# A change to a kernel

A Trainium2 kernel in raw Bass. Each change is traced through the code before it is run; then its result is given, and at the end why.

## The inputs

From the reference program:

~~~python
kernel_name = 'mk_xattn_seq_d1_seqx_r4_086c36'
~~~

The reference program's inputs, by name, type and shape:

~~~text
x: float32 [8, 256, 256]
ctx_1024: float32 [8, 77, 256]
L0_xattn_wq: float32 [256, 256]
L0_xattn_bq: float32 [256]
L0_xattn_wk: float32 [256, 256]
L0_xattn_bk: float32 [256]
L0_xattn_wv: float32 [256, 256]
L0_xattn_bv: float32 [256]
L0_xattn_wo: float32 [256, 256]
L0_xattn_bo: float32 [256]
L0_xattn_ln1_g: float32 [256]
L0_xattn_ln1_b: float32 [256]
L0_xattn_ln2_g: float32 [256]
L0_xattn_ln2_b: float32 [256]
L0_xattn_w1: float32 [256, 1024]
L0_xattn_b1: float32 [1024]
L0_xattn_w2: float32 [1024, 256]
L0_xattn_b2: float32 [256]
~~~

## The kernel

This version passes the check below. Parts that the changes do not touch are left out, as marked.

~~~python
import concourse.bass as bass
from concourse import mybir
from contextlib import ExitStack
def xattn_block_kernel(nc, x, ctx_in, wq, wk, wv, wo, w1, w2, columns, rows, out):
    f32, f16, i32 = mybir.dt.float32, mybir.dt.float16, mybir.dt.int32
    ALU, ACT, AX = mybir.AluOpType, mybir.ActivationFunctionType, mybir.AxisListType
    NBATCH, SQ, E = x.shape
    SK = ctx_in.shape[1]
    F = w1.shape[1]
    H = 16
    HD = E // H
    P = 128
    KT = E // P
    MT = F // P
    PAIRS = NBATCH // 2
    TOK = 2 * SQ
    TT = TOK // P
    NTOK = NBATCH * SQ
    CTOK = NBATCH * SK
    CSTART = [0, 128, 256, 384, CTOK - P]
    CTT = len(CSTART)
    CCH = CTOK // 2
    SK2 = 2 * SK
    NG = H // 2
    FILLS = [(0, 1, 2), (3, 4, 5), (6, 7)]
    NF = len(FILLS) * TT
    EPS = 1e-5
# ... lines 28 to 33 stand in the diff
        return 2 * ((pos % 2) * 4 + pos // 2) + slot % 2
    x_t = x.rearrange("b s e -> (b s) e").rearrange("(t p) e -> p t e", p=P)
    out_t = out.rearrange("b s e -> (b s) e").rearrange("(t p) e -> p t e", p=P)
    ctx_rows = ctx_in.rearrange("b s e -> (b s) e")
    stack = ExitStack()
    with stack:
        def sb(name, shape, dt):
            return stack.enter_context(nc.sbuf_tensor(name, shape, dt))
        def sem(name):
            return stack.enter_context(nc.semaphore(name))
        x_sb = sb("x_sb", [P, NTOK // P, E], f32)
# ... lines 45 to 51 left out
        c_sb = in_shared(f32, CTT * E, "p (t e) -> p t e", e=E)
        wraw = {n: in_shared(f32, KT * E, "p (c n) -> p c n", n=E) for n in ("q", "k", "v")}
# ... lines 54 to 56 left out
        wp = {n: sb(f"parts_{n}", [P, 2] + list(wraw[n].shape[1:]), f16) for n in wraw}
        cols = sb("cols", [P, 6 * KT + MT], f32)
        lng = {1: cols[:, 0:KT], 2: cols[:, 2 * KT:3 * KT]}
        lnb = {1: cols[:, KT:2 * KT], 2: cols[:, 3 * KT:4 * KT]}
        bcol = {"q": cols[:, 4 * KT:5 * KT], "k": cols[:, 5 * KT:6 * KT], "1": cols[:, 6 * KT:6 * KT + MT]}
        brows = sb("brows", [P, 3, E], f32)
        brow = {n: brows[:, j, :] for j, n in enumerate(("v", "o", "2"))}
        lnb1_rep = in_shared(f32, KT * P, "p (c n) -> p c n", n=P)
        bfull = {n: sb(f"bfull_{n}", [P, MT if n == "1" else KT], f32) for n in bcol}
        bscaled = {n: sb(f"bscaled_{n}", [P, KT], f32) for n in ("q", "k")}
        bv_full = sb("bv_full", [P, E], f32)
        bv_scaled = sb("bv_scaled", [P, E], f32)
# ... lines 69 to 73 left out
        scale_up = sb("scale_up", [P, 6], f32)
        scale_dn = sb("scale_dn", [P, 6], f32)
        sc_exp0 = sb("sc_exp0", [P, 1], f32)
        sc_exp = sb("sc_exp", [P, 1], f32)
        sc_vo = sb("sc_vo", [P, 1], f32)
        sc_12 = sb("sc_12", [P, 1], f32)
        COL = {"q": 0, "k": 1, "v": 2, "1": 3, "o": 4, "2": 5}
# ... lines 81 to 83 left out
        evenodd = sb("evenodd", [P, 2], f32)
        selector = sb("selector", [P, H], f16)
        zero = sb("zero", [P, 1], f32)
        c_hat = in_shared(f32, CTT * E, "p (t e) -> p t e", e=E)
        c_parts = in_shared(f16, CTT * E, "p (a t e) -> p a t e", a=2, e=E)
# ... lines 89 to 95 stand in the diff
        v_cur = sb("v_cur", [SK, 2, H, 32], f32)
        x_hat = sb("x_hat", [P, TT, E], f32)
        x_parts = sb("x_parts", [P, 2, TT, E], f16)
        xT = sb("xT", [P, 2, KT, TOK], f16)
        q_hi = sb("q_hi", [P, KT, TOK], f16)
        q_lo = sb("q_lo", [P, KT, TOK], f16)
        qpack = sb("qpack", [P, NG, TOK], f16)
# ... lines 103 to 120 left out
        def ln_buffers(n, w):
            small = {x: sb(f"ln{n}_{x}", [P, w], f32) for x in ("mean", "v", "h", "a", "b", "c", "y")}
            return dict(st=sb(f"ln{n}_st", [P, w, 6], f32), **small)
        ln_buf = {"rest": ln_buffers("rest", (PAIRS - 1) * TT), "2": ln_buffers("2", TT)}
        for n, w in (("c", CTT), ("1", TT)):
            ln_buf[n] = {x: t[:, 0:w] if x != "st" else t[:, 0:w, :] for x, t in ln_buf["rest"].items()}
# ... lines 127 to 134 stand in the diff
        ld_cols, ld_rows = sem("ld_cols"), sem("ld_rows")
        pool_const = sem("pool_const")
        consts_ready = sem("consts_ready")
        lnb_rep_ready = sem("lnb_rep_ready")
        ln_step = {n: sem(f"ln_step_{n}") for n in ("c", "1", "rest", "2")}
        hat_ready = {n: sem(f"hat_ready_{n}") for n in ("c", "1", "2")}
        hi_ready = {n: sem(f"hi_ready_{n}") for n in ("c", "1", "2", "o")}
        rest_ready = sem("rest_ready")
        centred = sem("centred")
        lo_ready = {n: sem(f"lo_ready_{n}") for n in ("c", "1", "2", "o")}
        cT_done, cT_hi, cT_lo = sem("cT_done"), sem("cT_hi"), sem("cT_lo")
        bias_mm = {"a": sem("bias_mm_a"), "b": sem("bias_mm_b")}
        gained = {"a": sem("gained_a_ready"), "b": sem("gained_b_ready")}
        amax_ready = {"a": sem("amax_ready_a"), "b": sem("amax_ready_b")}
        amax_shared = {"a": sem("amax_shared_a"), "b": sem("amax_shared_b")}
        scale_step = {"a": sem("scale_step_a"), "b": sem("scale_step_b")}
        scales_ready = {"a": sem("scales_ready_a"), "b": sem("scales_ready_b")}
# ... lines 152 to 159 stand in the diff
        q_done, qhi_ready, qlo_ready = sem("q_done"), sem("qhi_ready"), sem("qlo_ready")
        qpack_ready = sem("qpack_ready")
        s_done, smax_ready = sem("s_done"), sem("smax_ready")
        mhi_ready, m_ready, mT_done, mT_copied, m_rows = [sem(n) for n in (
            "mhi_ready", "m_ready", "mT_done", "mT_copied", "m_rows")]
        st_done, exp_done = sem("st_done"), sem("exp_done")
# ... lines 166 to 173 left out
        def wait(eng, s, value):
            if isinstance(value, int) and value <= 0:
                return
            eng.wait_ge(s, value)
        @block.sync
        def _(sp):
            for i, (lo, hi) in enumerate(((0, 4), (4, 5))):
                src = ctx_rows[0:4 * P, :].rearrange("(t p) e -> p t e", p=P) if i == 0 else \
                    ctx_rows[CTOK - P:CTOK, :].rearrange("(t p) e -> p t e", p=P)
                sp.dma_start(c_sb[:, lo:hi, :], src).then_inc(ld_c[i], 16)
# ... lines 184 to 205 stand in the diff
                    sp.wait_ge((qhi_ready, qlo_ready)[part], a * KT + KT)
                    for role in ((0, 2) if part == 0 else (1,)):
                        for j in range(4):
                            sp.dma_start(qpack[32 * role:32 * role + 32, 2 * j:2 * j + 2, :],
                                         src[32 * j:32 * j + 32, :, :]).then_inc(qpack_ready, 16)
            def store(f, t0, t1):
                for t in range(t0, t1):
                    sp.wait_ge(out_ready, f * TT + t + 1)
                    sp.dma_start(out_t[:, bass.ds(f * TT + t, 1), :], x1_res[:, t:t + 1, :]).then_inc(out_stored, 16)
# ... lines 215 to 224 left out
        def _(pool):
# ... lines 226 to 240 left out
            for first in (0, 16):
                const_step(pool.affine_select(out=selector[96:128, :], in_=selector[96:128, :],
                                              compare_op=ALU.not_equal, fill=SEL, base=-first,
                                              pattern=[[-1, H]], channel_multiplier=1))
# ... lines 245 to 260 stand in the diff
                    .then_inc(vcur_ready, 1)
                pool.wait_ge(ld_rows, 16)
                pool.wait_ge(vcur_ready, a + 1)
                wait(pool, x1_ready, a * TT)
                pool.tensor_tensor(x_res[:, :, :], x_sb[:, bass.ds(a * TT, TT), :],
                                   brow["o"][:, None, :].broadcast_to([P, TT, E]), ALU.add).then_inc(xres_ready, 1)
                pool.wait_ge(xres_ready, a + 1)
            def x1_with_bias(a):
                pool.wait_ge(x1_ready, a * TT + TT)
                wait(pool, out_stored, a * TT * 16)
                pool.tensor_tensor(x1_res[:, :, :], x1[:, :, :],
                                   brow["2"][:, None, :].broadcast_to([P, TT, E]), ALU.add).then_inc(x1res_ready, 1)
                pool.wait_ge(x1res_ready, a + 1)
            def normalise_x(a):
                pool.wait_ge(hi_ready["1"], a)
                pool.wait_ge(lo_ready["1"], a)
# ... lines 277 to 283 stand in the diff
                pool.wait_ge(hat_ready["1"], a + 1)
                pool.wait_ge(xT_done, 2 * a)
                pool.tensor_tensor(x_parts[:, 0], x_hat[:, :, :], zero[:, :, None].broadcast_to([P, TT, E]), ALU.add)\
                    .then_inc(hi_ready["1"], 1)
                pool.wait_ge(hi_ready["1"], a + 1)
# ... lines 289 to 307 stand in the diff
        def _(act):
            def hi_part(n, a, src, dst):
                act.wait_ge(hat_ready[n], a + 1)
                act.activation(dst[:, 0], src[:, :, :], ACT.Copy).then_inc(hi_ready[n], 1)
            act.dma_start(cols[:, :], columns).then_inc(ld_cols, 16)
            act.dma_start(brows[:, :, :], rows.partition_broadcast(P)).then_inc(ld_rows, 16)
            act.wait_ge(pool_const, CONSTS)
# ... lines 315 to 342 stand in the diff
                    .then_inc(whi_ready[n], 1)
            def exps(a, s0, s1):
                for s in range(s0, s1):
                    act.wait_ge(st_done, a * NG + s + 1)
                    b0 = 2 * (s % 2)
                    act.activation(probs[:, 2 * s:2 * s + 2, :], bank[0:SK, b0:b0 + 2, :], ACT.Exp,
                                   scale=sc_exp[0:SK, :]).then_inc(exp_done, 1)
# ... lines 350 to 365 left out
            def gelus(f, m0, m1):
                for m in range(m0, m1):
                    act.wait_ge(f1_done, f * MT + m + 1)
                    if m >= 2:
                        act.wait_ge(glo_ready, f * MT + m - 1)
                    act.activation(g_full[:, m % 2, :], bank[:, 6 + m % 2, :], ACT.Gelu,
                                   bias=bfull["1"][:, m:m + 1], scale=scale_dn[:, 3:4]).then_inc(gelu_done, 1)
                    act.wait_ge(gelu_done, f * MT + m + 1)
                    act.activation(g_hi[:, m, :], g_full[:, m % 2, :], ACT.Copy, scale=scale_up[:, 3:4])\
                        .then_inc(ghi_ready, 1)
            def pair(a, mlp=True, nxt=True):
                if mlp:
# ... lines 378 to 383 stand in the diff
                if nxt:
                    queries_hi(a + 1, 1)
                exps(a, 3, 6)
                copy_o(a, 0)
                exps(a, 6, 8)
                for g in range(1, 4):
# ... lines 390 to 403 stand in the diff
            pair(PAIRS - 1, nxt=False)
            mlp_front(PAIRS - 1)
            gelus(PAIRS - 1, 0, MT)
        @block.vector
        def _(dve):
            def row_stats(n, t, src):
                dve.bn_stats(ln_buf[n]["st"][:, t, :], src).then_inc(ln_step[n], 1)
            def inv_std(n, a, tiles, between=None):
                b = ln_buf[n]
                steps = tiles + 10 + 3 * NEWTON
                at = a * steps
# ... lines 415 to 432 left out
                dve.tensor_scalar(vec("mean"), vec("a"), 0.5, None, ALU.mult).then_inc(ln_step[n], 1)
# ... lines 434 to 443 left out
                for _ in range(NEWTON):
                    results(1)
                    dve.tensor_tensor(vec("a"), vec("y"), vec("y"), ALU.mult).then_inc(ln_step[n], 1)
                    results(1)
                    dve.tensor_tensor(vec("b"), vec("a"), vec("c"), ALU.mult).then_inc(ln_step[n], 1)
                    results(1)
                    dve.scalar_tensor_tensor(vec("y"), vec("b"), 1.5, vec("y"), ALU.add, ALU.mult)\
                        .then_inc(ln_step[n], 1)
                results(0)
                assert k == steps and not between, (k, steps, between)
            def normalised(n, t, src, hat):
# ... lines 455 to 464 stand in the diff
            def lo_part(n, a, src, dst):
                dve.wait_ge(hi_ready[n], a + 1)
                dve.tensor_tensor(dst[:, 1], src[:, :, :], dst[:, 0], ALU.subtract).then_inc(lo_ready[n], 1)
            def gain(n, g, group):
                dve.wait_ge(bias_mm[group], 1)
                for c in range(KT):
                    dve.tensor_scalar(wraw[n][:, c, :], wraw[n][:, c, :], lng[g][:, c:c + 1], None, ALU.mult)\
                        .then_inc(gained[group], 1)
            def magnitude(col, group, src, axis):
                dve.tensor_reduce(amax[group][:, col:col + 1], src, axis, ALU.max, apply_absolute_value=True)\
                    .then_inc(amax_ready[group], 1)
            def scales(group, lo, hi, pairs):
                s, m = scale_step[group], amax_all[group]
                dve.wait_ge(amax_shared[group], 1)
                if group == "a":
                    dve.tensor_tensor(mag[:, 0:3], m[:, 0:3], m[:, 3:6], ALU.max).then_inc(s, 1)
                    k = 1
                else:
                    dve.tensor_tensor(mag[:, 3:4], m[:, 0:1], m[:, 3:4], ALU.max).then_inc(s, 1)
                    dve.tensor_copy(mag[:, 4:6], m[:, 1:3]).then_inc(s, 1)
                    k = 2
                dve.wait_ge(s, k)
                dve.tensor_scalar(pow2[:, lo:hi], mag[:, lo:hi], 1e-30, None, ALU.max).then_inc(s, 1)
                dve.wait_ge(s, k + 1)
                dve.tensor_scalar(inv[:, lo:hi].bitcast(i32), pow2[:, lo:hi].bitcast(i32), 0x7F800000, None,
                                  ALU.bitwise_and).then_inc(s, 1)
                dve.wait_ge(s, k + 2)
                dve.tensor_scalar(scale_dn[:, lo:hi], inv[:, lo:hi], 1.0 / 16, None, ALU.mult).then_inc(s, 1)
                dve.wait_ge(s, k + 3)
                dve.reciprocal(scale_up[:, lo:hi], scale_dn[:, lo:hi]).then_inc(s, 1)
                dve.wait_ge(s, k + 4)
            def weight_lo(n, src):
                dve.wait_ge(whi_ready[n], 1)
                dve.scalar_tensor_tensor(wp[n][:, 1].rearrange("p c n -> p (c n)"),
                                         src.rearrange("p c n -> p (c n)"), scale_up[:, COL[n]:COL[n] + 1],
                                         wp[n][:, 0].rearrange("p c n -> p (c n)"),
                                         ALU.mult, ALU.subtract).then_inc(wlo_ready[n], 1)
            dve.wait_ge(ld_cols, 16)
# ... lines 503 to 564 stand in the diff
                    t, groups = fill // len(FILLS), FILLS[fill % len(FILLS)]
                    dve.wait_ge(s_done, a * NF + fill + 1)
                    s0, s1 = 2 * groups[0], 2 * groups[-1] + 2
                    dve.tensor_reduce(smax[:, t, s0:s1],
                                      bank[:, fill % 4, 0:(s1 - s0) * SK].rearrange("p (h k) -> p h k", k=SK),
                                      AX.X, ALU.max).then_inc(smax_ready, 1)
# ... lines 571 to 628 left out
            def mlp_front(f):
                dve.wait_ge(yT_done, 2 * f + 2)
                dve.tensor_copy(yT[:, :, :, SQ:2 * SQ], transposed(1)).then_inc(yT_second, 1)
            def gelu_lo(f, m):
                dve.wait_ge(ghi_ready, f * MT + m + 1)
                dve.scalar_tensor_tensor(g_lo[:, m, :], g_full[:, m % 2, :], scale_up[:, 3:4], g_hi[:, m, :],
                                         ALU.mult, ALU.subtract).then_inc(glo_ready, 1)
            def outputs(f, t):
                if t == 0:
                    dve.wait_ge(x1res_ready, f + 1)
# ... lines 639 to 684 stand in the diff
                mlp_front(f)
                maxima(a, *range(7))
# ... lines 687 to 698 left out
                if nxt:
                    copy_xT(a + 1)
                gelu_lo(f, 7)
                if nxt:
# ... lines 703 to 708 stand in the diff
                pair(i + 1)
            pair(PAIRS - 1, nxt=False)
            mlp_front(PAIRS - 1)
            for m in range(MT):
                gelu_lo(PAIRS - 1, m)
            for t in range(TT):
                outputs(PAIRS - 1, t)
        @block.tensor
        def _(pe):
            def split_product(dst, lhs, rhs, tiles):
                terms = [(c, a, b) for c in range(tiles) for a, b in ((0, 0), (0, 1), (1, 0))]
                for n, (c, a, b) in enumerate(terms):
                    mm = pe.matmul(dst, lhs(a, c), rhs(b, c), start=(n == 0), stop=(n == len(terms) - 1))
                return mm
            pe.wait_ge(lnb_rep_ready, 1)
            for n in ("k", "v", "q"):
                pe.wait_ge(ld_w[n], 16)
# ... lines 726 to 741 stand in the diff
                for part in range(2):
                    for c in range(KT):
                        at = (part * KT + c) * P
                        tr = pe.transpose(half16(t % 4)[:, at:at + P], c_parts[:, part, t, c * P:(c + 1) * P],
# ... lines 746 to 765 stand in the diff
                        pe.wait_ge(hi, a * tiles + t % tiles + 1)
                        pe.wait_ge(lo, a * tiles + t % tiles + 1)
# ... lines 768 to 788 stand in the diff
                        pe.wait_ge(smax_ready, a * NF + fill - 3)
                    for u, g in enumerate(groups):
                        mm = pe.matmul(bank[:, fill % 4, u * SK2:(u + 1) * SK2], qpack[0:96, g, t * P:(t + 1) * P],
                                       k_cur[0:96, 2 * g:2 * g + 2, kb:kb + SK], start=True, stop=True)
                    mm.then_inc(s_done, 1)
            def max_transposed(a):
                pe.wait_ge(m_ready, a + 1)
                for t in range(TT):
                    tr = pe.transpose(half16(4)[0:32, t * P:(t + 1) * P],
                                      m_parts[:, t, :, :].rearrange("p a h -> p (a h)"), ident16[:, :])
                tr.then_inc(mT_done, 1)
            def scores_t(a, s):
# ... lines 801 to 806 left out
                for u in range(2):
                    for b in range(2):
                        mm = pe.matmul(bank[0:SK, 2 * (s % 2) + u, b * SQ:(b + 1) * SQ],
# ... lines 810 to 845 left out
            def hidden(f, m):
                if m >= 2:
                    pe.wait_ge(gelu_done, f * MT + m - 1)
                split_product(bank[:, 6 + m % 2, :], lambda part, k: wp["1"][:, part, k, m * P:(m + 1) * P],
                              lambda part, k: yT[:, part, k, :], KT).then_inc(f1_done, 1)
            def mlp_out(f, t):
                if t == 0:
                    pe.wait_ge(gelu_done, f * MT + MT)
                    pe.wait_ge(glo_ready, f * MT + MT)
                if t >= 2:
                    pe.wait_ge(out_ready, f * TT + t - 1)
# ... lines 857 to 874 stand in the diff
                    mlp_front(f)
                    hidden(f, 0)
                scores(a, 4, 5, 6)
                if mlp:
                    hidden(f, 1)
                scores(a, 7, 8, 9)
                if mlp:
# ... lines 882 to 911 left out
                transpose_parts(o_parts, hi_ready["o"], lo_ready["o"], a, TT, onT_done)
                output_projection(a)
                if mlp:
                    mlp_out(f, 2)
                    mlp_out(f, 3)
                if nxt:
# ... lines 918 to 923 stand in the diff
            pe.wait_ge(wlo_ready["2"], 1)
            with pe.Fori(0, PAIRS - 2) as i:
                pair(i + 1)
            pair(PAIRS - 1, nxt=False)
            mlp_front(PAIRS - 1)
            for m in range(MT):
                hidden(PAIRS - 1, m)
# ... lines 931 to 951 left out
~~~

## The check

Each version is built for the chip and then run in the instruction-level simulator with its race detector on. The run must end, and the outputs must be finite and agree with the reference within bounds. A version can fail by a data race, a semaphore race, a deadlock, NaN or inf, wrong values, a read of memory that it has not written, or a refusal by the build. The simulator fills memory that was never written with NaN and refuses most reads of bytes that still belong to an earlier tile. The race detector takes semaphore waits and drains, with what follows from them, as order. Queue order serves between TensorE's matmuls and transposes, except in the row-tile case below; on another engine it does not order a compute instruction's write after an earlier compute instruction's read, whatever the distance. It also counts as data races, when nothing orders them, two engines on one PSUM bank and 32-partition quadrant, reads included; two matmuls from different row tiles of one tiling mode into one bank and quadrant; and two Pool instructions in which different Q7 cores both read or both write the same 16 partitions, the cores being counted from each operand's start partition. A wait on an engine's compute instruction covers its earlier compute instructions. Most reads of SBUF or PSUM bytes last written under another tensor's name are refused, padding included.

## Change 1, to the kernel above

~~~diff
--- before.py
+++ after.py
@@ -28,6 +28,7 @@
     SEL = 32768.0
     RSQRT_SEED = float(0x5F3759DF)
     NEWTON = 3
+    K_BANKS = (6, 7, 4, 5)
     CONSTS = 13
     def head_of(slot):
         pos = slot // 2
@@ -89,7 +90,7 @@
         cT = in_shared(f16, KT * CTOK, "p (a k n) -> p a k n", a=2, k=KT)
         k_hi = in_shared(f16, KT * CTOK // 2, "p (k n) -> p k n", k=KT)
         k_lo = in_shared(f16, KT * CTOK // 2, "p (k n) -> p k n", k=KT)
-        pack = sb("pack", [P, H, CTOK], f16)
+        pack = sb("pack", [P, NG, CTOK], f16)
         kpack = pack[0:96, :, :]
         v_all = sb("v_all", [SK, NBATCH, E], f32)
         k_cur = sb("k_cur", [P, H, SK2], f16)
@@ -127,8 +128,8 @@
         bank = stack.enter_context(nc.psum_tensor("bank", [P, 8, 512], f32))
         def half16(b):
             return bank[:, b, :].bitcast(f16)
-        def transposed(half):
-            return half16(4 + half).rearrange("p (a k n) -> p a k n", a=2, k=KT)
+        def transposed(half, first=4):
+            return half16(first + half).rearrange("p (a k n) -> p a k n", a=2, k=KT)
         ld_c = [sem(f"ld_c{i}") for i in range(2)]
         ld_x = [sem(f"ld_x{i}") for i in range(PAIRS)]
         ld_w = {n: sem(f"ld_w{n}") for n in wraw}
@@ -152,8 +153,8 @@
         whi_ready = {n: sem(f"whi_{n}") for n in wraw}
         wlo_ready = {n: sem(f"wlo_{n}") for n in wraw}
         k_mm, khi_ready, klo_ready = sem("k_mm"), sem("khi_ready"), sem("klo_ready")
-        kpack_loaded, kpack_masked = sem("kpack_loaded"), sem("kpack_masked")
-        v_mm, v_ready = sem("v_mm"), sem("v_ready")
+        kpack_loaded = sem("kpack_loaded")
+        v_mm, v_copied, v_ready = sem("v_mm"), sem("v_copied"), sem("v_ready")
         kcur_ready, vcur_ready = sem("kcur_ready"), sem("vcur_ready")
         xres_ready, x1res_ready = sem("xres_ready"), sem("x1res_ready")
         xT_done, xT_ready = sem("xT_done"), sem("xT_ready")
@@ -184,22 +185,21 @@
             for n, w in (("k", wk), ("v", wv), ("q", wq)):
                 sp.dma_start(wraw[n][:, :, :], w.rearrange("(c p) n -> p c n", p=P)).then_inc(ld_w[n], 16)
             sp.dma_start(x_sb[:, 0:TT, :], x_t[:, 0:TT, :]).then_inc(ld_x[0], 16)
+            sp.dma_start(wraw["1"][:, :, :], w1.rearrange("(c p) n -> p c n", p=P)).then_inc(ld_w["1"], 16)
             for hh in range(2):
                 for c1 in range(2):
                     src = wo.rearrange("(c k h r) n -> c h r k n", c=2, k=2, h=2)[c1, hh]
                     at = hh * 64 + c1 * 32
                     sp.dma_start(wraw["o"][at:at + 32, :, :], src).then_inc(ld_w["o"], 16)
-            sp.dma_start(wraw["1"][:, :, :], w1.rearrange("(c p) n -> p c n", p=P)).then_inc(ld_w["1"], 16)
             sp.dma_start(wraw["2"][:, :, :], w2.rearrange("(c p) n -> p c n", p=P)).then_inc(ld_w["2"], 16)
-            for part, src in ((0, k_hi), (1, k_lo)):
-                for j in range(4):
-                    sp.wait_ge(khi_ready, 2 * KT) if part == 0 else sp.wait_ge(klo_ready, 2 * KT)
-                    for role in ((0, 1) if part == 0 else (2,)):
-                        for u in range(2):
-                            dst = kpack[32 * role:32 * role + 32, 4 * j + u:4 * j + u + 3:2, :]
-                            sp.dma_start(dst, src[32 * j:32 * j + 32, :, :]).then_inc(kpack_loaded, 16)
             for i in range(1, PAIRS):
                 sp.dma_start(x_sb[:, i * TT:(i + 1) * TT, :], x_t[:, i * TT:(i + 1) * TT, :]).then_inc(ld_x[i], 16)
+            for part, src in ((0, k_hi), (1, k_lo)):
+                sp.wait_ge((khi_ready, klo_ready)[part], 2 * KT)
+                for j in range(4):
+                    for role in ((0, 1) if part == 0 else (2,)):
+                        sp.dma_start(kpack[32 * role:32 * role + 32, 2 * j:2 * j + 2, :],
+                                     src[32 * j:32 * j + 32, :, :]).then_inc(kpack_loaded, 16)
             def pack_q(a):
                 wait(sp, st_done, a * NG)
                 for part, src in ((0, q_hi), (1, q_lo)):
@@ -245,16 +245,12 @@
             const_step(pool.memset(zero[:, :], 0.0))
             const_step(pool.memset(v_cur[:, :, :, :], 0.0))
             const_step(pool.memset(v_cur[:, :, :, HD:HD + 1], 1.0))
-            for g in ("a", "b"):
+            def share_magnitudes(g):
                 pool.wait_ge(amax_ready[g], 6 if g == "a" else 4)
                 pool.partition_all_reduce(amax_all[g][:, :], amax[g][:, :], P,
                                           bass.bass_isa.ReduceOp.max).then_inc(amax_shared[g], 1)
                 pool.wait_ge(amax_shared[g], 1)
-            def copy_kv(a):
-                wait(pool, st_done, a * NG)
-                pool.tensor_copy(k_cur[0:96, :, :].bitcast(i32),
-                                 kpack[:, :, bass.ds(a * SK2, SK2)].bitcast(i32)).then_inc(kcur_ready, 1)
-                pool.wait_ge(kcur_ready, a + 1)
+            def copy_v(a):
                 wait(pool, pv_done, a * 4)
                 pool.tensor_copy(v_cur[:, :, :, 0:HD],
                                  v_all[:, bass.ds(2 * a, 2), :].rearrange("p b (h d) -> p b h d", h=H))\
@@ -277,7 +273,7 @@
                 pool.tensor_tensor(x_hat[:, :, :], x_sb[:, bass.ds(a * TT, TT), :],
                                    ln_buf["rest"]["mean"][:, bass.ds((a - 1) * TT, TT), None].broadcast_to([P, TT, E]),
                                    ALU.subtract).then_inc(centred, 1)
-                pool.wait_ge(centred, a)
+                pool.wait_ge(centred, a - 1)
                 pool.tensor_tensor(x_hat[:, :, :], x_hat[:, :, :],
                                    ln_buf["rest"]["y"][:, bass.ds((a - 1) * TT, TT), None].broadcast_to([P, TT, E]),
                                    ALU.mult).then_inc(hat_ready["1"], 1)
@@ -289,19 +285,33 @@
                 pool.tensor_tensor(x_parts[:, 1], x_hat[:, :, :], x_parts[:, 0], ALU.subtract)\
                     .then_inc(lo_ready["1"], 1)
                 pool.wait_ge(lo_ready["1"], a + 1)
-            pool.wait_ge(kpack_masked, 2)
-            pool.wait_ge(v_ready, NBATCH // 2)
+            share_magnitudes("a")
+            pool.wait_ge(bias_mm["b"], 1)
+            for c in range(KT):
+                pool.tensor_scalar(wraw["1"][:, c, :], wraw["1"][:, c, :], lng[2][:, c:c + 1], None, ALU.mult)\
+                    .then_inc(gained["b"], 1)
+                pool.wait_ge(gained["b"], c + 1)
+            pool.wait_ge(scales_ready["a"], 1)
+            for b in range(NBATCH // 2):
+                pool.wait_ge(v_copied, b + 1)
+                pool.tensor_tensor(v_all[:, 2 * b:2 * b + 2, :], v_all[:, 2 * b:2 * b + 2, :],
+                                   bv_scaled[0:SK, None, :].broadcast_to([SK, 2, E]), ALU.add).then_inc(v_ready, 1)
+                pool.wait_ge(v_ready, b + 1)
             pool.wait_ge(ld_rows, 16)
             for i in range(PAIRS):
                 pool.wait_ge(ld_x[i], 16)
-            copy_kv(0)
-            pool.wait_ge(rest_ready, 1)
-            normalise_x(1)
-            copy_kv(1)
+            share_magnitudes("b")
+            copy_v(0)
+            pool.wait_ge(scales_ready["b"], 1)
+            for n in ("1", "2"):
+                pool.tensor_scalar(wp[n][:, 0], wraw[n][:, :, :], scale_up[:, COL[n]:COL[n] + 1], None, ALU.mult)\
+                    .then_inc(whi_ready[n], 1)
+                pool.wait_ge(whi_ready[n], 1)
+            copy_v(1)
             x1_with_bias(0)
             with pool.Fori(0, PAIRS - 2) as i:
                 normalise_x(i + 2)
-                copy_kv(i + 2)
+                copy_v(i + 2)
                 x1_with_bias(i + 1)
             x1_with_bias(PAIRS - 1)
         @block.scalar
@@ -315,28 +325,29 @@
             act.activation(k_cur[96:128, :, :], selector[96:128, :, None].broadcast_to([32, H, SK2]),
                            ACT.Copy).then_inc(consts_ready, 1)
             hi_part("c", 0, c_hat, c_parts)
-            for n in ("k", "v", "q"):
-                if n == "k":
-                    act.wait_ge(scales_ready["a"], 1)
-                    act.wait_ge(gained["a"], 2 * KT + KT)
-                act.activation(wp[n][:, 0], wraw[n][:, :, :], ACT.Copy, scale=scale_up[:, COL[n]:COL[n] + 1])\
-                    .then_inc(whi_ready[n], 1)
             for t in range(CTT):
                 act.wait_ge(cT_done, t + 1)
                 act.activation(cT[:, 0, :, t * P:CSTART[t] + P],
                                half16(t % 4)[:, 0:2 * P].rearrange("p (k n) -> p k n", k=KT)
                                [:, :, t * P - CSTART[t]:], ACT.Copy)\
                     .then_inc(cT_hi, 1)
+            act.wait_ge(scales_ready["a"], 1)
+            act.wait_ge(gained["a"], 3 * KT)
+            for n in ("k", "q", "v"):
+                if n == "q":
+                    hi_part("1", 0, x_hat, x_parts)
+                act.activation(wp[n][:, 0], wraw[n][:, :, :], ACT.Copy, scale=scale_up[:, COL[n]:COL[n] + 1])\
+                    .then_inc(whi_ready[n], 1)
             for h in range(KT):
                 for c in range(2):
                     act.wait_ge(k_mm, 2 * h + c + 1)
-                    act.activation(k_hi[:, h, c * CCH:(c + 1) * CCH], bank[:, 4 + 2 * h + c, 0:CCH], ACT.Identity,
+                    act.activation(k_hi[:, h, c * CCH:(c + 1) * CCH], bank[:, K_BANKS[2 * h + c], 0:CCH], ACT.Identity,
                                    bias=bscaled["k"][:, h:h + 1]).then_inc(khi_ready, 1)
-            def queries_hi(a, h):
+            def queries_hi(a, h, first=4):
                 if h == 0:
                     wait(act, qpack_ready, a * 12 * 16)
                 act.wait_ge(q_done, a * KT + h + 1)
-                act.activation(q_hi[:, h, :], bank[:, 4 + h, :], ACT.Identity, bias=bscaled["q"][:, h:h + 1])\
+                act.activation(q_hi[:, h, :], bank[:, first + h, :], ACT.Identity, bias=bscaled["q"][:, h:h + 1])\
                     .then_inc(qhi_ready, 1)
             def weights_b(n):
                 act.activation(wp[n][:, 0], wraw[n][:, :, :], ACT.Copy, scale=scale_up[:, COL[n]:COL[n] + 1])\
@@ -378,6 +389,8 @@
                     mlp_front(a - 1)
                     gelus(a - 1, 0, MT)
                 exps(a, 0, 2)
+                if not mlp:
+                    hi_part("1", 1, x_hat, x_parts)
                 if nxt:
                     queries_hi(a + 1, 0)
                 exps(a, 2, 3)
@@ -390,14 +403,14 @@
                     copy_o(a, g)
                 back(a)
                 split_y(a)
-            act.wait_ge(hat_ready["1"], 1)
-            act.activation(x_parts[:, 0], x_hat[:, :, :], ACT.Copy).then_inc(hi_ready["1"], 1)
-            queries_hi(0, 0)
-            queries_hi(0, 1)
+            queries_hi(0, 0, first=2)
+            queries_hi(0, 1, first=2)
+            for b in range(NBATCH // 2):
+                act.wait_ge(v_mm, b + 1)
+                act.activation(v_all[:, 2 * b:2 * b + 2, :], bank[0:SK, b, :].rearrange("p (b n) -> p b n", b=2),
+                               ACT.Copy).then_inc(v_copied, 1)
             act.wait_ge(scales_ready["b"], 1)
-            act.wait_ge(gained["b"], KT)
-            for n in ("o", "1", "2"):
-                weights_b(n)
+            weights_b("o")
             pair(0, mlp=False)
             with act.Fori(0, PAIRS - 2) as i:
                 pair(i + 1)
@@ -455,10 +468,7 @@
                 b = ln_buf[n]
                 return dve.tensor_scalar(hat[:, t, :], src, b["mean"][:, t:t + 1], b["y"][:, t:t + 1],
                                          ALU.subtract, ALU.mult)
-            def layer_norm(n, src, tiles, hat):
-                for t in range(tiles):
-                    row_stats(n, t, src(t))
-                inv_std(n, 0, tiles)
+            def all_normalised(n, src, tiles, hat):
                 for t in range(tiles):
                     ins = normalised(n, t, src(t), hat)
                 ins.then_inc(hat_ready[n], 1)
@@ -503,62 +513,70 @@
             dve.tensor_copy(lnb1_rep[:, :, :], lnb[1][:, :, None].broadcast_to([P, KT, P])).then_inc(lnb_rep_ready, 1)
             dve.wait_ge(ld_c[0], 16)
             dve.wait_ge(ld_c[1], 16)
-            layer_norm("c", lambda t: c_sb[:, t, :], CTT, c_hat)
+            for t in range(CTT):
+                row_stats("c", t, c_sb[:, t, :])
+            inv_std("c", 0, CTT)
+            all_normalised("c", lambda t: c_sb[:, t, :], CTT, c_hat)
+            dve.wait_ge(ld_x[0], 16)
+            for t in range(TT):
+                row_stats("1", t, x_sb[:, t, :])
+            lo_part("c", 0, c_hat, c_parts)
             for n in ("k", "v", "q"):
                 gain(n, 1, "a")
             dve.wait_ge(gained["a"], 3 * KT)
             for n in ("q", "k", "v"):
                 magnitude(COL[n], "a", wraw[n][:, :, :], AX.XY)
-            dve.wait_ge(ld_cols, 16)
-            dve.tensor_tensor(bfull["q"][:, :], bank[:, 0, 0:KT], bcol["q"][:, :], ALU.add).then_inc(consts_ready, 1)
-            dve.tensor_tensor(bfull["k"][:, :], bank[:, 0, KT:2 * KT], bcol["k"][:, :], ALU.add)\
+            dve.tensor_tensor(bfull["q"][:, :], bank[:, 6, 0:KT], bcol["q"][:, :], ALU.add).then_inc(consts_ready, 1)
+            dve.tensor_tensor(bfull["k"][:, :], bank[:, 6, KT:2 * KT], bcol["k"][:, :], ALU.add)\
                 .then_inc(consts_ready, 1)
             dve.wait_ge(ld_rows, 16)
-            dve.tensor_tensor(bv_full[:, :], bank[:, 1, 0:E], brow["v"][:, :], ALU.add).then_inc(consts_ready, 1)
+            dve.tensor_tensor(bv_full[:, :], bank[:, 5, 0:E], brow["v"][:, :], ALU.add).then_inc(consts_ready, 1)
             dve.wait_ge(consts_ready, 4)
             magnitude(3, "a", bfull["q"][:, :], AX.X)
             magnitude(4, "a", bfull["k"][:, :], AX.X)
             magnitude(5, "a", bv_full[:, :], AX.X)
-            lo_part("c", 0, c_hat, c_parts)
             dve.wait_ge(pool_const, CONSTS)
             for u in range(2):
                 dve.tensor_reduce(evenodd[:, u:u + 1], blocks[:, u:8:2], AX.X, ALU.add).then_inc(consts_ready, 1)
-            scales("a", 0, 3, None)
-            for n in ("q", "k"):
-                dve.tensor_scalar(bscaled[n][:, :], bfull[n][:, :], scale_up[:, COL[n]:COL[n] + 1], None, ALU.mult)
-            dve.tensor_scalar(bv_scaled[:, :], bv_full[:, :], scale_up[:, 2:3], None, ALU.mult)
-            dve.tensor_tensor(sc_exp0[:, :], scale_dn[:, 0:1], scale_dn[:, 1:2], ALU.mult)\
-                .then_inc(scales_ready["a"], 1)
-            dve.wait_ge(scales_ready["a"], 1)
-            dve.tensor_scalar(sc_exp[:, :], sc_exp0[:, :], float(HD) ** -0.5, None, ALU.mult)\
-                .then_inc(scales_ready["a"], 1)
-            for n in ("k", "v", "q"):
-                weight_lo(n, wraw[n][:, :, :])
+            def scales_a():
+                scales("a", 0, 3, None)
+                for n in ("q", "k"):
+                    dve.tensor_scalar(bscaled[n][:, :], bfull[n][:, :], scale_up[:, COL[n]:COL[n] + 1], None, ALU.mult)
+                dve.tensor_scalar(bv_scaled[:, :], bv_full[:, :], scale_up[:, 2:3], None, ALU.mult)
+                dve.tensor_tensor(sc_exp0[:, :], scale_dn[:, 0:1], scale_dn[:, 1:2], ALU.mult)\
+                    .then_inc(scales_ready["a"], 1)
+                dve.wait_ge(scales_ready["a"], 1)
+                dve.tensor_scalar(sc_exp[:, :], sc_exp0[:, :], float(HD) ** -0.5, None, ALU.mult)\
+                    .then_inc(scales_ready["a"], 1)
+            inv_std("1", 0, TT, {9: scales_a})
             for t in range(CTT):
                 dve.wait_ge(cT_hi, t + 1)
                 dve.tensor_copy(cT[:, 1, :, t * P:CSTART[t] + P],
                                 half16(t % 4)[:, 2 * P:4 * P].rearrange("p (k n) -> p k n", k=KT)
                                 [:, :, t * P - CSTART[t]:]).then_inc(cT_lo, 1)
-            for h in range(KT):
-                for c in range(2):
-                    dve.wait_ge(khi_ready, 2 * h + c + 1)
-                    dve.scalar_tensor_tensor(k_lo[:, h, c * CCH:(c + 1) * CCH], bank[:, 4 + 2 * h + c, 0:CCH],
-                                             bscaled["k"][:, h:h + 1], k_hi[:, h, c * CCH:(c + 1) * CCH],
-                                             ALU.add, ALU.subtract).then_inc(klo_ready, 1)
-            dve.wait_ge(ld_x[0], 16)
-            layer_norm("1", lambda t: x_sb[:, t, :], TT, x_hat)
-            for b in range(NBATCH // 2):
-                dve.wait_ge(v_mm, b + 1)
-                dve.tensor_tensor(v_all[:, 2 * b:2 * b + 2, :], bank[0:SK, b, :].rearrange("p (b n) -> p b n", b=2),
-                                  bv_scaled[0:SK, None, :].broadcast_to([SK, 2, E]), ALU.add).then_inc(v_ready, 1)
+            weight_lo("k", wraw["k"][:, :, :])
+            all_normalised("1", lambda t: x_sb[:, t, :], TT, x_hat)
+            def keys_lo(kk):
+                h, c = kk // 2, kk % 2
+                dve.wait_ge(khi_ready, kk + 1)
+                dve.scalar_tensor_tensor(k_lo[:, h, c * CCH:(c + 1) * CCH], bank[:, K_BANKS[kk], 0:CCH],
+                                         bscaled["k"][:, h:h + 1], k_hi[:, h, c * CCH:(c + 1) * CCH],
+                                         ALU.add, ALU.subtract).then_inc(klo_ready, 1)
             lo_part("1", 0, x_hat, x_parts)
-            def copy_xT(a):
+            keys_lo(0)
+            weight_lo("q", wraw["q"][:, :, :])
+            keys_lo(1)
+            keys_lo(2)
+            keys_lo(3)
+            weight_lo("v", wraw["v"][:, :, :])
+            def copy_xT(a, first=4):
                 for half in range(2):
                     dve.wait_ge(xT_done, 2 * a + half + 1)
-                    dve.tensor_copy(xT[:, :, :, half * SQ:(half + 1) * SQ], transposed(half)).then_inc(xT_ready, 1)
-            def queries_lo(a, h):
+                    dve.tensor_copy(xT[:, :, :, half * SQ:(half + 1) * SQ], transposed(half, first))\
+                        .then_inc(xT_ready, 1)
+            def queries_lo(a, h, first=4):
                 dve.wait_ge(qhi_ready, a * KT + h + 1)
-                dve.scalar_tensor_tensor(q_lo[:, h, :], bank[:, 4 + h, :], bscaled["q"][:, h:h + 1],
+                dve.scalar_tensor_tensor(q_lo[:, h, :], bank[:, first + h, :], bscaled["q"][:, h:h + 1],
                                          q_hi[:, h, :], ALU.add, ALU.subtract).then_inc(qlo_ready, 1)
             def maxima(a, *fills):
                 for fill in fills:
@@ -639,46 +657,54 @@
                 dve.wait_ge(f2_done, f * TT + t + 1)
                 dve.scalar_tensor_tensor(x1_res[:, t, :], bank[:, 6 + t % 2, 0:E], sc_12[:, :], x1_res[:, t, :],
                                          ALU.mult, ALU.add).then_inc(out_ready, 1)
-            copy_xT(0)
-            queries_lo(0, 0)
-            queries_lo(0, 1)
-            dve.wait_ge(kpack_loaded, 24 * 16)
+            def mask_k(a):
+                wait(dve, st_done, a * NG)
+                for u in range(2):
+                    dve.tensor_scalar(k_cur[0:96, u:H:2, :], kpack[:, :, bass.ds(a * SK2, SK2)],
+                                      evenodd[0:96, u:u + 1], None, ALU.mult).then_inc(kcur_ready, 1)
+            copy_xT(0, first=0)
+            queries_lo(0, 0, first=2)
+            queries_lo(0, 1, first=2)
+            for i in range(1, PAIRS):
+                dve.wait_ge(ld_x[i], 16)
+            for t in range((PAIRS - 1) * TT):
+                row_stats("rest", t, x_sb[:, TT + t, :])
             dve.wait_ge(consts_ready, 6)
-            for u in range(2):
-                dve.tensor_scalar(kpack[:, u:H:2, :], kpack[:, u:H:2, :], evenodd[0:96, u:u + 1], None, ALU.mult)\
-                    .then_inc(kpack_masked, 1)
-            dve.wait_ge(ld_cols, 16)
-            gain("1", 2, "b")
-            dve.wait_ge(gained["b"], KT)
-            magnitude(0, "b", wraw["1"][:, :, :], AX.XY)
+            dve.wait_ge(kpack_loaded, 12 * 16)
+            mask_k(0)
             dve.wait_ge(ld_w["o"], 64)
             magnitude(1, "b", wraw["o"][:, :, :], AX.XY)
             dve.wait_ge(ld_w["2"], 16)
             magnitude(2, "b", wraw["2"][:, :, :], AX.XY)
+            dve.wait_ge(bias_mm["b"], 1)
             dve.wait_ge(ld_cols, 16)
-            dve.tensor_tensor(bfull["1"][:, :], bank[:, 6, 0:MT], bcol["1"][:, :], ALU.add).then_inc(consts_ready, 1)
+            dve.tensor_tensor(bfull["1"][:, :], bank[:, 7, 0:MT], bcol["1"][:, :], ALU.add).then_inc(consts_ready, 1)
             dve.wait_ge(consts_ready, 7)
             magnitude(3, "b", bfull["1"][:, :], AX.X)
+            dve.wait_ge(gained["b"], KT)
+            magnitude(0, "b", wraw["1"][:, :, :], AX.XY)
+            inv_std("rest", 0, (PAIRS - 1) * TT)
+            dve.tensor_copy(ln_buf["rest"]["h"][:, :], ln_buf["rest"]["y"][:, :]).then_inc(rest_ready, 1)
             maxima(0, *range(NF))
             max_scaled(0)
             max_rows(0)
+            for t in range(TT):
+                ins = dve.tensor_scalar(x_hat[:, t, :], x_sb[:, TT + t, :], ln_buf["rest"]["mean"][:, t:t + 1],
+                                        ln_buf["rest"]["y"][:, t:t + 1], ALU.subtract, ALU.mult)
+            ins.then_inc(hat_ready["1"], 1)
             scales("b", 3, 6, None)
             dve.tensor_tensor(sc_vo[:, :], scale_dn[:, 2:3], scale_dn[:, 4:5], ALU.mult)
             dve.tensor_tensor(sc_12[:, :], scale_dn[:, 3:4], scale_dn[:, 5:6], ALU.mult)\
                 .then_inc(scales_ready["b"], 1)
-            for i in range(1, PAIRS):
-                dve.wait_ge(ld_x[i], 16)
-            for t in range((PAIRS - 1) * TT):
-                row_stats("rest", t, x_sb[:, TT + t, :])
-            inv_std("rest", 0, (PAIRS - 1) * TT)
-            dve.tensor_copy(ln_buf["rest"]["h"][:, :], ln_buf["rest"]["y"][:, :]).then_inc(rest_ready, 1)
             dve.wait_ge(scales_ready["b"], 1)
+            lo_part("1", 1, x_hat, x_parts)
             weight_lo("o", wraw["o"][:, :, :])
             copy_xT(1)
             queries_lo(1, 0)
             queries_lo(1, 1)
-            for n in ("1", "2"):
-                weight_lo(n, wraw[n][:, :, :])
+            weight_lo("1", wraw["1"][:, :, :])
+            mask_k(1)
+            weight_lo("2", wraw["2"][:, :, :])
             back(0)
             def pair(a, nxt=True):
                 f = a - 1
@@ -703,6 +729,8 @@
                     queries_lo(a + 1, 0)
                     queries_lo(a + 1, 1)
                 outputs(f, 0)
+                if nxt:
+                    mask_k(a + 1)
                 back(a, lambda: outputs(f, 1), {9: lambda: outputs(f, 2)})
                 outputs(f, 3)
             with dve.Fori(0, PAIRS - 2) as i:
@@ -726,16 +754,15 @@
             for j, n in enumerate(("q", "k")):
                 for h in range(KT):
                     for c in range(KT):
-                        pe.matmul(bank[:, 0, j * KT + h:j * KT + h + 1], wraw[n][:, c, h * P:(h + 1) * P],
+                        pe.matmul(bank[:, 6, j * KT + h:j * KT + h + 1], wraw[n][:, c, h * P:(h + 1) * P],
                                   lnb[1][:, c:c + 1], start=(c == 0), stop=(c == KT - 1))
             for c in range(KT):
-                mm = pe.matmul(bank[:, 1, 0:E], lnb1_rep[:, c, :], wraw["v"][:, c, :],
+                mm = pe.matmul(bank[:, 5, 0:E], lnb1_rep[:, c, :], wraw["v"][:, c, :],
                                start=(c == 0), stop=(c == KT - 1))
             mm.then_inc(bias_mm["a"], 1)
             pe.wait_ge(pool_const, 4)
             pe.wait_ge(hi_ready["c"], 1)
             pe.wait_ge(lo_ready["c"], 1)
-            pe.wait_ge(consts_ready, 4)
             for t in range(CTT):
                 if t >= 4:
                     pe.wait_ge(cT_lo, t - 3)
@@ -746,20 +773,7 @@
                                           ident16[:, :])
                 tr.then_inc(cT_done, 1)
             pe.wait_ge(cT_lo, CTT)
-            pe.wait_ge(wlo_ready["k"], 1)
-            for h in range(KT):
-                for c in range(2):
-                    split_product(bank[:, 4 + 2 * h + c, 0:CCH],
-                                  lambda part, k: wp["k"][:, part, k, h * P:(h + 1) * P],
-                                  lambda part, k: cT[:, part, k, c * CCH:(c + 1) * CCH], KT).then_inc(k_mm, 1)
-            pe.wait_ge(wlo_ready["v"], 1)
-            for b in range(NBATCH):
-                mm = split_product(bank[0:SK, b // 2, (b % 2) * E:(b % 2 + 1) * E],
-                                   lambda part, k: cT[:, part, k, b * SK:(b + 1) * SK],
-                                   lambda part, k: wp["v"][:, part, k, :], KT)
-                if b % 2:
-                    mm.then_inc(v_mm, 1)
-            def transpose_parts(parts, hi, lo, a, tiles, done):
+            def transpose_parts(parts, hi, lo, a, tiles, done, first=4):
                 for t in range(TT):
                     half = t // 2
                     if tiles == TT or t == 0:
@@ -768,21 +782,47 @@
                     for part in range(2):
                         for c in range(KT):
                             at = (t % 2) * P
-                            tr = pe.transpose(transposed(half)[:, part, c, at:at + P],
+                            tr = pe.transpose(transposed(half, first)[:, part, c, at:at + P],
                                               parts[:, part, t, c * P:(c + 1) * P], ident16[:, :])
                     if t % 2:
                         tr.then_inc(done, 1)
-            def queries(a):
+            def queries(a, first=4):
                 pe.wait_ge(xT_ready, 2 * a + 2)
                 for h in range(KT):
-                    split_product(bank[:, 4 + h, :], lambda part, k: wp["q"][:, part, k, h * P:(h + 1) * P],
+                    split_product(bank[:, first + h, :], lambda part, k: wp["q"][:, part, k, h * P:(h + 1) * P],
                                   lambda part, k: xT[:, part, k, :], KT).then_inc(q_done, 1)
+            pe.wait_ge(wlo_ready["k"], 1)
+            pe.wait_ge(consts_ready, 6)
+            for h in range(KT):
+                for c in range(2):
+                    split_product(bank[:, K_BANKS[2 * h + c], 0:CCH],
+                                  lambda part, k: wp["k"][:, part, k, h * P:(h + 1) * P],
+                                  lambda part, k: cT[:, part, k, c * CCH:(c + 1) * CCH], KT).then_inc(k_mm, 1)
+            transpose_parts(x_parts, hi_ready["1"], lo_ready["1"], 0, 1, xT_done, first=0)
+            pe.wait_ge(wlo_ready["q"], 1)
+            queries(0, first=2)
+            pe.wait_ge(klo_ready, 2 * KT)
+            pe.wait_ge(ld_w["1"], 16)
+            pe.wait_ge(ld_cols, 16)
+            for m in range(MT):
+                for c in range(KT):
+                    mm = pe.matmul(bank[:, 7, m:m + 1], wraw["1"][:, c, m * P:(m + 1) * P], lnb[2][:, c:c + 1],
+                                   start=(c == 0), stop=(c == KT - 1))
+            mm.then_inc(bias_mm["b"], 1)
+            pe.wait_ge(wlo_ready["v"], 1)
+            pe.wait_ge(qlo_ready, KT)
+            for b in range(NBATCH):
+                mm = split_product(bank[0:SK, b // 2, (b % 2) * E:(b % 2 + 1) * E],
+                                   lambda part, k: cT[:, part, k, b * SK:(b + 1) * SK],
+                                   lambda part, k: wp["v"][:, part, k, :], KT)
+                if b % 2:
+                    mm.then_inc(v_mm, 1)
             def scores(a, *fills):
                 for fill in fills:
                     t, groups = fill // len(FILLS), FILLS[fill % len(FILLS)]
                     kb = t // (TT // 2) * SK
                     if fill == 0:
-                        pe.wait_ge(kcur_ready, a + 1)
+                        pe.wait_ge(kcur_ready, 2 * a + 2)
                         pe.wait_ge(qpack_ready, (a + 1) * 12 * 16)
                         wait(pe, x1_ready, a * TT)
                     if fill >= 4:
@@ -857,18 +897,6 @@
                 split_product(bank[:, 6 + t % 2, 0:E],
                               lambda part, k: (g_hi, g_lo)[part][:, k, t * P:(t + 1) * P],
                               lambda part, k: wp["2"][:, part, k, :], MT).then_inc(f2_done, 1)
-            pe.wait_ge(v_ready, NBATCH // 2)
-            pe.wait_ge(wlo_ready["q"], 1)
-            pe.wait_ge(klo_ready, 2 * KT)
-            transpose_parts(x_parts, hi_ready["1"], lo_ready["1"], 0, 1, xT_done)
-            queries(0)
-            pe.wait_ge(ld_w["1"], 16)
-            pe.wait_ge(ld_cols, 16)
-            for m in range(MT):
-                for c in range(KT):
-                    mm = pe.matmul(bank[:, 6, m:m + 1], wraw["1"][:, c, m * P:(m + 1) * P], lnb[2][:, c:c + 1],
-                                   start=(c == 0), stop=(c == KT - 1))
-            mm.then_inc(bias_mm["b"], 1)
             def pair(a, mlp=True, nxt=True):
                 f = a - 1
                 if mlp:
@@ -918,6 +946,7 @@
                     scores(a + 1, 0, 1, 2, 3)
                 if mlp:
                     pe.wait_ge(out_ready, a * TT)
+            pe.wait_ge(v_copied, NBATCH // 2)
             scores(0, 0, 1, 2, 3)
             pair(0, mlp=False)
             pe.wait_ge(wlo_ready["1"], 1)
~~~

### Trace

1. The hunks in order, facts only.
 - `K_BANKS = (6, 7, 4, 5)`; `pack` goes from H to NG slots; `transposed(half, first=4)`.
 - Semaphores: `kpack_masked` goes, `v_copied` arrives.
 - SP: w1 loads before wo; the later x tiles load before the kpack DMAs, which become 12.
 - Pool: `copy_kv` becomes `copy_v`. `wait_ge(centred, a - 1)`. Pool now gains w1, adds `bv_scaled` to `v_all`, and makes the high parts of w1 and w2. `normalise_x(1)` and the `rest_ready` wait go.
 - Act: cT copies precede the weight splits; order k, `hi_part("1",0)`, q, v; V evacuation; `hi_part("1",1)` in pair 0.
 - DVE: "1" statistics move early, `scales_a` runs inside `inv_std`, `mask_k` is added, x_hat for pair 1 is made here, and "rest" statistics come earlier.
 - PE: bias rows go to banks 6 and 5, first x transposes to 0 and 1, first queries to 2 and 3, w1 bias to 7, and V runs after the queries.

2. kpack layout. With E = 256, KT = 2 the old slots were 4j+u and 4j+u+2. The new g is 2j and 2j+1, and `k_cur[0:96, u:H:2, :]` puts g at slot 2g+u, giving 4j+u and 4j+u+2. These are the same heads. DMA count: part 0 is 4 × 2, part 1 is 4 × 1, total 12, matching `wait_ge(kpack_loaded, 12 * 16)`. Shapes [96, 8, SK2] agree on both sides, and the [96,1] scalar starts at partition 0. `pack` shrinks.

3. `kcur_ready`. Each `mask_k` adds 2, so after pair a the count is 2a+2, which `scores` awaits. The overwrite of `k_cur` waits `st_done` at a*NG, which covers PE's earlier scores of pair a-1. Rows 96:128 stay with Act. Trips: `mask_k(0)`, `mask_k(1)`, then 2 and 3 from the loop's `a + 1`. This closes.

4. Is `centred, a - 1` too weak? Pool's first call is now `normalise_x(2)` in the Fori. It raises `centred` to 1 and waits 1; the next raises it to 2 and waits 2. The count is exact, because the call for pair 1 left Pool.

5. `hat_ready["1"]`: DVE gives 1 and 2, Pool 3 at a = 2, matching a+1. `hi_ready["1"]`: Act 1 and 2, then Pool waits 2 and gives 3. `lo_ready["1"]` counts likewise. Without `rest_ready`, who orders Pool's reads of "rest" mean and y? `hi_ready["1"] >= 2` comes from Act after `hat_ready["1"] >= 2`, from a DVE instruction after `inv_std("rest")`. Ordered.

6. `ln_buf["c"]` and `["1"]` are views of "rest". `row_stats("1")` overwrites `st` after `inv_std("c")` has ended with `results(0)`. `inv_std("1")` overwrites mean and y that `all_normalised("c")` reads on the same DVE, and queue order does not serve there. But `lo_part("c")` lies between and waits `hi_ready["c"]`, which Act raises after `hat_ready["c"]`. For "rest" after "1", `lo_part("1", 0)` does the same. Both close.

7. `inv_std("1", 0, TT, {9: scales_a})`: the trigger is in left-out lines, but `back` already passes a dict with key 9. `scales_a` needs `amax_shared["a"]`; Pool waits six `amax_ready["a"]`, all issued before. Act waits `scales_ready["a"]` only after its cT copies, and those need just `hi_ready["c"]` and `lo_ready["c"]`. No cycle.

8. `consts_ready`: Act 1, DVE biases to 4, evenodd to 6, w1 bias 7 only after DVE has waited 6. PE's wait for 6 precedes the k products, so the DVE reads of bank 6 and bank 5 are over before PE rewrites them. The c transposes use 0-3 only, so dropping the old wait for 4 exposes no bank.

9. PSUM in the prologue.
 - K banks 6,7,4,5 are read by Act, then DVE after `khi_ready`, the same index on both.
 - x transposes enter 0 and 1 after `cT_lo` reaches CTT, and DVE copies those with `first=0`.
 - Queries in 2 and 3 are read by Act then DVE, both with `first=2`.
 - The w1 bias enters bank 7 after `klo_ready` 4. DVE reads it before `maxima`, while PE's next work is scores in 0-3.
 - V enters 0-3 after `qlo_ready` KT, and DVE's `copy_xT` precedes that.
 - `scores(0)` waits `v_copied` 4.
 
 No two engines meet in a bank.

10. Pool's new work. The w1 gain waits `bias_mm["b"]`, which follows PE's raw reads and its `ld_w["1"]` and `ld_cols` waits. DVE's magnitude waits `gained["b"]` KT. The V add follows `v_copied` and `scales_ready["a"]`, the latter covering `bv_scaled`; each is SBUF, which matters since the Trainium skill's PSUM page bars GpSimd from PSUM. w1 and w2 high parts follow `scales_ready["b"]`, and DVE had waited `ld_w["2"]`. Every operand of this new Pool work starts at partition 0, so the cores keep their partitions.

11. Prologue cycle check. DVE `weight_lo("k")` needs Act's k split; Act's `hi_part("1",0)` then needs `all_normalised("1")`, which comes next on DVE; `lo_part` follows; Act does q, v and k_hi; DVE does `keys_lo` and the q and v low parts. PE then has its transposes, DVE copies, queries run, and V follows. `share_magnitudes("b")` needs four magnitudes, of w1, wo, w2 and bfull; none waits on Pool except `gained["b"]`, given earlier. All acyclic.

12. x_hat and x_parts for pair 1. DVE rewrites x_hat after `copy_xT(0)` waited `xT_done`, behind PE's wait on `lo_ready["1"]`. Act rewrites `x_parts[:, 0]` after `exps(0, 0, 2)`, whose `st_done` covers PE's pair-0 transposes. DVE's `lo_part("1", 1)` likewise follows `xT_done` 2.

13. Can `hi_part("1", 1)` deadlock? It stands behind `exps(0, 0, 2)`, so PE must issue `scores_t(0, 0)` and `scores_t(0, 1)` before the pair-1 x transposes. That PE order is in left-out lines. DVE is not in the way: `max_rows(0)` and `scales("b")` precede its `lo_part("1", 1)`. Act's next item is `queries_hi(a + 1, 0)`, which fits queries after two score steps, but does not settle where the transposes stand. The printed lines show no cycle.

14. DVE's `mask_k(1)` waits `st_done` 8 before `weight_lo("2")` and `back(0)`. Act's `exps` and `copy_o` run to 8 without a printed need of either; `copy_xT(1)` and `queries_lo(1)` stand earlier. Pool's `copy_v(1)` waits pair 0, which needs `xres_ready` 1 and the w parts, given earlier. In the loop, `mask_k(a + 1)` comes after `outputs(f, 0)` and before `back`, and scores of a+1 follow later.

15. Weighing. Counts, bank moves and reused statistics close. The riskiest new access is Act's write of `x_parts[:, 0]` in pair 0: its data order is closed by `act.wait_ge(st_done, a * NG + s + 1)`, and its liveness rests on the hidden PE order. No fault appears in the printed lines, so the forecast is that the version passes, with deadlock as the remaining risk.

Verdict before the run: it passes the check (chance of passing: 77 in 100).

### Result

The version passed the check.

## Why change 1 passed

A near version deadlocked:

~~~text
DeadlockException: Deadlock detected!
simulate(): machine quiescent with 7 timeline(s) still parked — deadlock:
  Core 0: PL waits for an instruction of its own.
  The program has branches, so an instruction said to be still to come may never run.
  Core 0: PL is stuck at I-305 (RegisterAlu, just before kernel.py:277): centred (Sem129) is 1 and must be >= 2. PL I-285 (TensorTensor, kernel.py:273) adds 1 on each pass of its loop, and PL is stuck in that loop at I-305.
[cut]
~~~

From that version to this one:

~~~diff
--- before.py
+++ after.py
@@ -274,5 +274,5 @@
                                    ln_buf["rest"]["mean"][:, bass.ds((a - 1) * TT, TT), None].broadcast_to([P, TT, E]),
                                    ALU.subtract).then_inc(centred, 1)
-                pool.wait_ge(centred, a)
+                pool.wait_ge(centred, a - 1)
                 pool.tensor_tensor(x_hat[:, :, :], x_hat[:, :, :],
                                    ln_buf["rest"]["y"][:, bass.ds((a - 1) * TT, TT), None].broadcast_to([P, TT, E]),
~~~

One place where the change could break was the count on `centred`. The change removes Pool's `normalise_x(1)` from the prologue; DVE now writes `x_hat` for pair 1. Pool's first call is therefore `normalise_x(i + 2)` in the Fori, with a = 2. Its subtract, the only printed increment of `centred`, raises the semaphore to 1. The line `pool.wait_ge(centred, a - 1)` asks for 1, and on the next trip for 2 after the second increment, so each wait is met exactly and still covers the write of `x_hat` that the multiply reads.

The near version differs only in that line: `pool.wait_ge(centred, a)`. At a = 2 it asks for 2 while the one subtract issued has given 1. Its message says just that: `centred (Sem129) is 1 and must be >= 2`, with the TensorTensor that adds 1 per pass in the same loop in which Pool is stuck, so Pool waits for its own later instruction. In the kernel before the change the wait on `a` was right, because `normalise_x(1)` ran first and gave the first increment.

The rule, a wait on a semaphore that only its own queue raises may not exceed the increments issued ahead of it on that queue, comes from the code and the message.

On a chip. No chip run of this version is shown, and a pass in the simulator leaves that open.

The trace in hindsight. The forecast was right. Step 4 decided it: it counts 1 and 2 against waits of 1 and 2 and names the departed call for pair 1 as the reason. Step 5's counts for `hat_ready["1"]`, `hi_ready["1"]` and `lo_ready["1"]` recount correctly: two from DVE and Act, the third from Pool at a = 2.

One clause of step 7 is false: the cT copies do not need just `hi_ready["c"]` and `lo_ready["c"]`. The fifth transpose stands behind `pe.wait_ge(cT_lo, t - 3)`, and DVE raises `cT_lo` only after the `inv_std` call that runs `scales_a`. No cycle follows, since `scales_a` waits only on Pool's `amax_shared["a"]` and on DVE's own results. Step 9 calls the scores PE's next work after the w1 bias, but the V products stand between, also in banks 0-3, so its conclusion holds. Step 13 left the PE order around the pair-1 transposes open because those lines are left out; the pass settles that no deadlock arises there. Step 7 rested on the left-out body of `inv_std` for key 9, and the pass settles that too. Step 15 ranked the `x_parts` write as riskiest, while the near run shows a fault at the `centred` wait, already closed by step 4.

To carry over. When a change moves the first call of a helper out of a queue and its waits are computed from the trip index, recount each semaphore that only this helper raises, from the first remaining call; semaphores whose increments another engine takes over one for one keep their old targets, while `kcur_ready`, now raised twice per pair, needed a new one.
